# A change to a kernel

A Trainium2 kernel in Tile for eight cores. Each change is traced through the code before it is run; then its result is given, and at the end why.

## The inputs

From the reference program:

~~~python
kernel_name = 'mk_flamingo_gated_d2_seqx_r8_4fc3f5'
~~~

The reference program's inputs, by name, type and shape, before any split over the cores:

~~~text
x: bfloat16 [16, 128, 128]
ctx_1024: bfloat16 [16, 120, 128]
g_xattn: bfloat16 [2]
g_ffn: bfloat16 [2]
L0_xattn_Wq: bfloat16 [128, 128]
L0_xattn_bq: bfloat16 [128]
L0_xattn_Wk: bfloat16 [128, 128]
L0_xattn_bk: bfloat16 [128]
L0_xattn_Wv: bfloat16 [128, 128]
L0_xattn_bv: bfloat16 [128]
L0_xattn_Wo: bfloat16 [128, 128]
L0_xattn_bo: bfloat16 [128]
L0_ffn_norm_scale: bfloat16 [128]
L0_ffn_wg: bfloat16 [128, 16]
L0_ffn_bg: bfloat16 [16]
L0_ffn_w1: bfloat16 [16, 128, 256]
L0_ffn_b1: bfloat16 [16, 256]
L0_ffn_w2: bfloat16 [16, 128, 128]
L0_ffn_b2: bfloat16 [16, 128]
L1_xattn_Wq: bfloat16 [128, 128]
L1_xattn_bq: bfloat16 [128]
L1_xattn_Wk: bfloat16 [128, 128]
L1_xattn_bk: bfloat16 [128]
L1_xattn_Wv: bfloat16 [128, 128]
L1_xattn_bv: bfloat16 [128]
L1_ffn_W_exp: bfloat16 [128, 512]
L1_ffn_b_exp: bfloat16 [512]
L1_ffn_up_weights: bfloat16 [9, 256, 2, 2]
L1_ffn_up_bias: bfloat16 [512]
L1_ffn_down_weights: bfloat16 [9, 256, 2, 2]
L1_ffn_W_con: bfloat16 [512, 128]
L1_ffn_b_con: bfloat16 [128]
L1_ffn_down_bias: bfloat16 [128]
~~~

## The kernel

This version passes the check below.

~~~python
import math
import numpy as np
import ml_dtypes
import concourse.bass as bass
from concourse import mybir
ACTF = mybir.ActivationFunctionType
ALU = mybir.AluOpType
AX = mybir.AxisListType
F32 = mybir.dt.float32
BF16 = mybir.dt.bfloat16
CORES = ("core_a", "core_b", "hbm")
S, M, D, E = 128, 120, 128, 16
EPS = 1e-5
BIG = 3.0e38
def input_shard_spec():
    return {"x": (CORES, None, None), "ctx_1024": (CORES, None, None)}
C_ID = 0
C_MASK = 128
C_EROW = 132
C_N = 136
def _consts():
    c = np.zeros((128, C_N), np.float32)
    p = np.arange(128)
    c[p, C_ID + p] = 1
    for i in range(4):
        c[:, C_MASK + i] = (p % 32) // 8 == i
        c[:, C_EROW + i] = p % 32 == i
    return c.astype(ml_dtypes.bfloat16)
def _sel():
    z = np.zeros((128, 18, 128), np.float32)
    p = np.arange(128)
    for k in range(7):
        lo = 2 ** k
        n, c = p // (2 * lo), p // lo % 2
        if k < 4:
            z[n[c == 0], 2 * k, p[c == 0]] = 1
            z[n[c == 1], 2 * k + 1, p[c == 1]] = 1
        else:
            z[c * 2 ** (6 - k) + n, 4 + k, p] = 1
        z[2 * (p % lo) + c, 11 + k, p] = 1
    return z.reshape(128, 18 * 128).astype(ml_dtypes.bfloat16)
def kernel(tc, ins, outs):
    nc = tc.nc
    out = outs[0]
    cst = nc.inline_tensor(_consts(), name="ctab")
    csel = nc.inline_tensor(_sel(), name="ctab2")
    kclamp = 1.702 * 7.0 / (1.0 + math.exp(-1.702 * 7.0))
    with (
        tc.manual_schedule(),
        tc.tile_pool(name="w", bufs=1) as w,
        tc.tile_pool(name="a", bufs=1) as a,
        tc.tile_pool(name="ps", bufs=1, space=bass.MemoryType.PSUM) as ps,
    ):
        def prep(shape=(128, 512), dt=F32, tag="prep"):
            return ps.tile(list(shape), dt, name=tag, bufs=2 if tag in ("big0", "big1") else 1)
        def small(b, shape=(128, 512), dt=F32):
            return ps.tile(list(shape), dt, name=f"small{b}", bufs=1)
        def big(b, shape=(128, 512)):
            return ps.tile(list(shape), F32, name=f"big{b}", bufs=2)
        def sb(b, shape, dt, name, bufs=1):
            return a.tile(list(shape), dt, name=f"{name}_{b}", bufs=bufs)
        def tile(name, shape, dt=BF16):
            return w.tile(list(shape), dt, name=name)
        def load(t, src, eng=nc.sync):
            eng.dma_start(out=t, in_=src)
        row = lambda n: ins[n].rearrange("(r d) -> r d", d=128)
        colv = lambda n: ins[n].rearrange("(r p) -> p r", p=128)
        x_in = tile("x_in", [128, 2, 128])
        ct = tile("ct", [128, C_N])
        wk, wq, wv, wo = [tile(n, [128, 128]) for n in ("wk", "wq", "wv", "wo")]
        ctx = tile("ctx", [128, 2, 128])
        cols = tile("cols", [128, 14])
        brow = tile("brow", [1, 3, 128])
        gat = tile("gat", [128, 4])
        wg = tile("wg", [128, 16])
        bg = tile("bg", [128, 16])
        w1 = tile("w1", [128, E, 256])
        w2 = tile("w2", [128, E, 128])
        b2 = tile("b2", [16, 128])
        zs = tile("zs", [128, 18, 128])
        ut = tile("ut", [64, 16 * 127])
        dt_ = tile("dt_", [128, 1016])
        uv = tile("uv", [128, 2, 2, 4])
        dv = tile("dv", [128, 2, 2, 4])
        wexp = tile("wexp", [128, 512])
        wcon = tile("wcon", [128, 4, 128])
        wq1, wk1, wv1 = [tile(n, [128, 128]) for n in ("wq1", "wk1", "wv1")]
        brow2 = tile("brow2", [2, 128])
        upw = ins["L1_ffn_up_weights"].rearrange("k q a b -> k (q a b)")
        dnw = ins["L1_ffn_down_weights"].rearrange("k q a b -> k (q a b)")
        uoff = [16 * (2 ** k - 1) for k in range(7)]
        doff = [sum(2 ** (9 - q) for q in range(k)) for k in range(7)]
        w1d = ins["L0_ffn_w1"].rearrange("e h d -> h e d")
        ones = tile("ones", [128, 128])
        nc.vector.memset(ones[:], 1.0)
        hot = tile("hot", [128, 512])
        nc.gpsimd.memset(hot[:], 1.0)
        def heat(n, cols=512, tag="spare"):
            heater = prep((128, 512), F32, tag)
            for _ in range(n):
                nc.tensor.matmul(heater[:, 0:cols], hot[:, 0:128], hot[:, 0:cols], start=True, stop=True)
        load(x_in[:], ins["x"].rearrange("b s d -> s b d"))
        load(ct[:], cst[:, :])
        load(wk[:], ins["L0_xattn_Wk"][:, :])
        load(ctx[:M], ins["ctx_1024"].rearrange("b s d -> s b d"))
        load(wq[:], ins["L0_xattn_Wq"][:, :])
        load(cols[:, 1:2], colv("L0_xattn_bk"))
        load(cols[:, 0:1], colv("L0_xattn_bq"))
        load(wv[:], ins["L0_xattn_Wv"][:, :])
        load(wo[:], ins["L0_xattn_Wo"][:, :])
        load(wk1[:], ins["L1_xattn_Wk"][:, :])
        load(wq1[:], ins["L1_xattn_Wq"][:, :])
        load(cols[:, 4:5], colv("L1_xattn_bk"))
        load(cols[:, 3:4], colv("L1_xattn_bq"))
        load(gat[:, 0:2], ins["g_xattn"].rearrange("(a e) -> a e", a=1).broadcast_to([128, 2]))
        load(gat[:, 2:4], ins["g_ffn"].rearrange("(a e) -> a e", a=1).broadcast_to([128, 2]))
        load(cols[:, 13:14], colv("L0_xattn_bv"))
        load(brow[:, 1], row("L0_xattn_bo"))
        load(wv1[:], ins["L1_xattn_Wv"][:, :])
        load(brow[:, 2], row("L1_xattn_bv"))
        for t in range(2):
            load(uv[:, t], upw[7 + t].rearrange("(n o f) -> o n f", n=2, f=4))
        for t in range(2):
            load(dv[:, t], dnw[7 + t].rearrange("(n o f) -> o n f", n=2, f=4))
        zsd = csel[:, :].rearrange("p (z q) -> p z q", q=128)
        def up_load(k, eng):
            f = 4 * 2 ** k
            nn = 2 ** (6 - k)
            for c in range(2 if k >= 4 else 1):
                load(ut[c * nn:c * nn + nn, uoff[k]:uoff[k] + 4 * f].rearrange("n (j f) -> n j f", j=4)[:, :, 0:f - c],
                     upw[k].rearrange("(j n f) -> n j f", j=4, f=f)[:, :, c:f], eng)
        load(cols[:, 2:3], colv("L0_ffn_norm_scale"))
        b1z = tile("b1z", [128, 256])
        nc.vector.memset(b1z[:], 0.0)
        for c in range(2):
            load(b1z[64 * c:64 * c + 16], ins["L0_ffn_b1"][:, :])
        load(wg[:], ins["L0_ffn_wg"][:, :])
        load(bg[:], ins["L0_ffn_bg"].rearrange("(a e) -> a e", a=1).broadcast_to([128, 16]))
        load(w1[:, 0:4], w1d[:, 0:4])
        load(w1[:, 4:10], w1d[:, 4:10])
        load(zs[0:64, 0:11], zsd[0:64, 0:11])
        for k in (0, 1, 4, 5):
            up_load(k, nc.sync)
        load(w1[:, 10:16], w1d[:, 10:16])
        load(b2[:], ins["L0_ffn_b2"][:, :])
        load(w2[:], ins["L0_ffn_w2"].rearrange("e h d -> h e d"))
        def down_load(k, eng):
            r = 2 ** k
            nn = 2 ** (8 - k)
            load(dt_[0:2 * r, doff[k]:doff[k] + 2 * nn].rearrange("r (n f) -> r n f", n=nn),
                 dnw[k].rearrange("(n r f) -> r n f", n=nn, f=2), eng)
        load(wexp[:], ins["L1_ffn_W_exp"][:, :])
        load(zs[:, 11:18], zsd[:, 11:18])
        for k in range(7):
            down_load(k, nc.sync)
        load(cols[:, 9:13], colv("L1_ffn_b_exp"))
        load(wcon[:], ins["L1_ffn_W_con"].rearrange("(j o) d -> o j d", j=4))
        load(cols[:, 5:9], colv("L1_ffn_up_bias"))
        load(brow2[0:1], row("L1_ffn_b_con"))
        load(brow2[1:2], row("L1_ffn_down_bias"))
        mhalf = tile("mhalf", [128, 2], F32)
        nc.vector.memset(mhalf[:], -0.5)
        epsv = tile("epsv", [128, 2], F32)
        nc.vector.memset(epsv[:, 0:1], EPS)
        nc.vector.memset(epsv[:, 1:2], EPS * EPS / (1.0 + EPS))
        onef = tile("onef", [128, 1], F32)
        nc.vector.memset(onef[:], 1.0)
        warm = tile("warm", [128, 4], F32)
        nc.scalar.activation(warm[:, 0:1], mhalf[:, 0:1], ACTF.Exp)
        negm = [tile(f"negm{b}", [128, 4, 32]) for b in range(2)]
        lpad = [tile(f"lpad{b}", [128, 20], F32) for b in range(2)]
        vaug = [tile(f"vaug{b}", [128, E, 9]) for b in range(2)]
        for b in range(2):
            nc.gpsimd.memset(negm[b][:], 0.0)
            nc.gpsimd.memset(vaug[b][:], 1.0)
            nc.gpsimd.memset(lpad[b][:], BIG)
        for k in (6, 3):
            up_load(k, nc.gpsimd)
        def transpose(outp, in_, k=128):
            nc.tensor.transpose(outp, in_, ct[:k, C_ID:C_ID + k])
        def ln_stats(b, xt, tag, n=1):
            st = sb(b, [128, 6], F32, "st" + tag)
            mv = sb(b, [128, 2], F32, "mv" + tag)
            v = sb(b, [128, n], F32, "v" + tag)
            nc.vector.bn_stats(st[:], xt)
            nc.vector.bn_aggr(mv[:], st[:])
            nc.vector.tensor_tensor(v[:], mv[:, 1:2].broadcast_to([128, n]), epsv[:, 0:n], ALU.add)
            return mv, v
        def rpow(b, v, tag, n=1):
            r = sb(b, [128, n], F32, "r" + tag)
            nc.gpsimd.tensor_tensor(r[:], v[:], mhalf[:, 0:n], ALU.pow)
            return r
        def center(b, xt, mv, r, tag):
            xn = sb(b, [128, 128], BF16, "xn" + tag)
            nc.vector.tensor_scalar(xn[:], xt, mv[:, 0:1], r, op0=ALU.subtract, op1=ALU.mult)
            return xn
        def tsmall(b, t):
            p = small(b, (128, 128), BF16)
            transpose(p[:], t[:])
            return p
        x1, base, x2, x3 = [None] * 2, [None] * 2, [None] * 2, [None] * 2
        wT = tile("wT", [128, 4, 128])
        vec = tile("vec", [128, 3], F32)
        ctxT = tile("ctxT", [128, 2, M])
        kbd = [tile(f"kbd{b}", [128, 4, M]) for b in range(2)]
        tg = tile("tg", [128, 4], F32)
        mask = ct[:, C_MASK:C_MASK + 4].unsqueeze(2).broadcast_to([128, 4, M])
        mv, v, r1, xn1, xnT, qT = [None] * 2, [None] * 2, [None] * 2, [None] * 2, [None] * 2, [None] * 2
        for b in range(2):
            mv[b], v[b] = ln_stats(b, x_in[:, b], "1")
            r1[b] = rpow(b, v[b], "1")
        heat(6, 512)
        pw = prep((128, 128), BF16)
        transpose(pw[:], wk[:])
        nc.vector.tensor_copy(wT[:, 0], pw[:])
        for b in range(2):
            xn1[b] = center(b, x_in[:, b], mv[b], r1[b][:], "1")
        pc = prep((128, 2, 128), BF16, "big1")
        for b in range(2):
            nc.tensor.transpose(pc[:, b, 0:M], ctx[:M, b], ct[:M, C_ID:C_ID + M])
        nc.scalar.copy(ctxT[:], pc[:, :, 0:M])
        p = tsmall(0, xn1[0])
        xnT[0] = sb(0, [128, 128], BF16, "xnT")
        nc.scalar.copy(xnT[0][:], p[:])
        pw = prep((128, 128), BF16)
        transpose(pw[:], wq[:])
        nc.scalar.copy(wT[:, 1], pw[:])
        pk = prep((128, 2, M), F32, "big1")
        nc.tensor.matmul(pk[:], wT[:, 0], ctxT[:], start=True, stop=True)
        p = tsmall(1, xn1[1])
        xnT[1] = sb(1, [128, 128], BF16, "xnT")
        nc.scalar.copy(xnT[1][:], p[:])
        nc.vector.tensor_copy(vec[:, 0:2], cols[:, 0:2])
        nc.vector.scalar_tensor_tensor(kbd[0][:], pk[:, 0].unsqueeze(1).broadcast_to([128, 4, M]), vec[:, 1:2], mask,
                                       op0=ALU.add, op1=ALU.mult)
        kT1 = tile("kT1", [128, M])
        nc.scalar.activation(kT1[:], pk[:, 1], ACTF.Identity, bias=vec[:, 1:2])
        up_load(2, nc.gpsimd)
        nc.gpsimd.tensor_tensor(kbd[1][:], kT1[:].unsqueeze(1).broadcast_to([128, 4, M]), mask, ALU.mult)
        def query_mm(b):
            pq = small(b, (128, 128))
            nc.tensor.matmul(pq[:], wT[:, 1], xnT[b][:], start=True, stop=True)
            return pq
        def query(b, pq):
            qT[b] = sb(b, [128, 128], BF16, "qT")
            nc.vector.tensor_scalar(qT[b][:], pq[:], vec[:, 0:1], 8.0 ** -0.5, op0=ALU.add, op1=ALU.mult)
        def max_mm(b, j, tag):
            rr = slice(32 * j, 32 * j + 32)
            s1 = prep((128, 4, M), F32, tag)
            nc.tensor.matmul(s1[:].rearrange("p i k -> p (i k)"), qT[b][rr], kbd[b][rr].rearrange("p i k -> p (i k)"),
                             start=True, stop=True)
            return s1
        def max_red(b, j, s1):
            nc.vector.tensor_reduce(negm[b][:, j, 0:4], s1[:], axis=AX.X, op=ALU.max, negate=True)
        nT, pT = [None] * 2, [None] * 2
        def max_t(b, eng):
            pn = tsmall(b, negm[b][:].rearrange("p j c -> p (j c)").unsqueeze(1)[:, 0])
            nT[b] = sb(b, [128, 128], BF16, "nT")
            (nc.scalar.copy if eng else nc.vector.tensor_copy)(nT[b][:], pn[:])
            pT[b] = sb(b, [128, 4, 4, 128], BF16, "pT")
        def prob_mm(b, js, tags):
            s2 = [prep((128, 512), F32, t) for t in tags]
            for i in range(4):
                for j, s in zip(js, s2):
                    rr = slice(32 * j, 32 * j + 32)
                    o = s[:M, i * 128:i * 128 + 128]
                    nc.tensor.matmul(o, kbd[b][rr, i], qT[b][rr], start=True, stop=False)
                    nc.tensor.matmul(o, ct[rr, C_EROW + i:C_EROW + i + 1].broadcast_to([32, M]), nT[b][rr],
                                     start=False, stop=True)
            return s2
        def prob_exp(b, j, s):
            nc.scalar.activation(pT[b][:M, j].rearrange("p i q -> p (i q)"), s[:M], ACTF.Exp)
        po = [None] * 2
        def pv_mm(b, hs):
            if hs[0] == 0:
                po[b] = small(b, (128, E, 9))
            for h in hs:
                nc.tensor.matmul(po[b][:, h], pT[b][:M, h // 4, h % 4], vaug[b][:M, h], start=True, stop=True)
        obs = [None] * 2
        def attn_o(b):
            rec = sb(b, [128, E], F32, "rec")
            nc.vector.reciprocal(rec[:], po[b][:, :, 8])
            ob = obs[b] = sb(b, [128, E, 8], BF16, "ob")
            nc.vector.tensor_tensor(ob[:], po[b][:, :, 0:8], rec[:].unsqueeze(2).broadcast_to([128, E, 8]), ALU.mult)
        def attn_w(b, fill):
            pot = attn_w1(b)
            fill()
            return attn_w2(b, pot)
        def attn_w1(b):
            pot = small(b, (128, 128), BF16)
            transpose(pot[:], obs[b][:].rearrange("p h d -> p (h d)"))
            return pot
        def attn_w2(b, pot):
            oT = sb(b, [128, 128], BF16, "oT")
            nc.vector.tensor_copy(oT[:], pot[:])
            px = small(b, (128, 128))
            nc.tensor.matmul(px[:], oT[:], wT[:, 3], start=True, stop=True)
            return px
        def attn_x(b, px):
            x1[b] = tile(f"x1_{b}", [128, 128], F32)
            nc.vector.scalar_tensor_tensor(x1[b][:], px[:], tg[:, 0:1], xr[:, b], op0=ALU.mult, op1=ALU.add)
        ident4 = ct[:, C_ID:C_ID + 128].unsqueeze(1).broadcast_to([128, 4, 128])
        cu = tile("cu", [128, 2, 2, 2, 2])
        cd = tile("cd", [128, 2, 2, 2, 2])
        dgu = tile("dgu", [128, 4, 4, 128])
        dgd = tile("dgd", [128, 4, 4, 128])
        def diag_u(j, eng):
            eng.tensor_tensor(dgu[:, j], ident4,
                              cu[:, j // 2, j % 2].rearrange("p a b -> p (a b)").unsqueeze(2).broadcast_to([128, 4, 128]),
                              ALU.mult)
        def diag_d(i, eng):
            eng.tensor_tensor(dgd[:, i], ident4,
                              cd[:, i // 2, i % 2].rearrange("p a b -> p (a b)").unsqueeze(2).broadcast_to([128, 4, 128]),
                              ALU.mult)
        def coef_up():
            for j1 in range(2):
                for j0 in range(2):
                    nc.gpsimd.tensor_tensor(
                        cu[:, j1, j0],
                        uv[:, 1].rearrange("p i0 (i1 c) -> p c i1 i0", c=2)[:, j1],
                        uv[:, 0].rearrange("p n (i0 c) -> p n c i0", c=2)[:, j1, j0].unsqueeze(1).broadcast_to([128, 2, 2]),
                        ALU.mult)
        fu = [None, None]
        fuo = [8 * (2 ** k - 1) for k in range(7)]
        fus = tile("fus", [128, 1016])
        def sel_up(ks):
            if ks[0] == 0:
                fu[0], fu[1] = bank((128, 504)), bank()
            for k in ks:
                nn, lo = 2 ** (6 - k), 2 ** k
                dst = fu[1][:, 0:512] if k == 6 else fu[0][:, fuo[k]:fuo[k] + 8 * lo]
                if k >= 4:
                    src = ut[0:2 * nn, uoff[k]:uoff[k] + 16 * lo].rearrange("n (j r w c) -> n c j w r", j=4, w=2, c=2)
                    nc.tensor.matmul(dst.rearrange("p (j w r) -> p j w r", j=4, w=2), zs[0:2 * nn, 4 + k], src[:, 0],
                                     start=True, stop=True)
                    continue
                src = ut[0:nn, uoff[k]:uoff[k] + 16 * lo].rearrange("n (j r w c) -> n c j w r", j=4, w=2, c=2)
                for c in range(2):
                    nc.tensor.matmul(dst.rearrange("p (j w r) -> p j w r", j=4, w=2), zs[0:nn, 2 * k + c], src[:, c],
                                     start=(c == 0), stop=(c == 1))
        xn2T = [tile(f"xn2T{b}", [128, 128]) for b in range(2)]
        gT = [tile(f"gT{b}", [16, 128]) for b in range(2)]
        gbc = [tile(f"gbc{b}", [128, E, 128]) for b in range(2)]
        mv2, r2 = [None] * 2, [None] * 2
        b2s = tile("b2s", [16, 128])
        def moe_const():
            nc.vector.tensor_scalar(vec[:, 2:3], cols[:, 2:3], (1.0 + EPS) ** -0.5, None, op0=ALU.mult)
            nc.vector.tensor_scalar(tgs[:], tg[:, 2:3], gscale, None, op0=ALU.mult)
            nc.scalar.activation(b2s[:], b2[:], ACTF.Copy, scale=1.0 / gscale)
            b1o = b1z[64:80, 1:256:2]
            nc.vector.tensor_scalar(b1o, b1o, 1.0, None, op0=ALU.add)
        v2s = [None] * 2
        def ln2_ops(b):
            st = sb(b, [128, 6], F32, "st2")
            mv2[b] = sb(b, [128, 2], F32, "mv2")
            v2 = v2s[b] = sb(b, [128, 2], F32, "v2")
            r2[b] = sb(b, [128, 2], F32, "r2")
            nc.vector.bn_stats(st[:], x1[b][:])
            yield
            nc.vector.bn_aggr(mv2[b][:], st[:])
            yield
            nc.vector.tensor_tensor(v2[:], mv2[b][:, 1:2].broadcast_to([128, 2]), epsv[:], ALU.add)
            nc.gpsimd.tensor_tensor(r2[b][:, 1:2], v2[:, 1:2], mhalf[:, 0:1], ALU.pow)
        def ln2_a(b):
            for _ in ln2_ops(b):
                pass
            return v2s[b]
        def ln2_p(b, v2):
            nc.gpsimd.tensor_tensor(r2[b][:, 0:1], v2[:, 0:1], mhalf[:, 0:1], ALU.pow)
        def ln2_b(b):
            xn = center(b, x1[b][:], mv2[b], r2[b][:, 1:2], "2")
            return tsmall(b, xn)
        def ln2_c(b, p, eng):
            if eng:
                nc.scalar.activation(xn2T[b][:], p[:], ACTF.Copy, scale=vec[:, 2:3])
            else:
                nc.vector.tensor_scalar(xn2T[b][:], p[:], vec[:, 2:3], None, op0=ALU.mult)
        nmx, sel, th = [None] * 2, [None] * 2, [None] * 2
        def router_l(b):
            pl = small(b, (128, 16))
            nc.tensor.matmul(pl[:], xn2T[b][:], wg[:], start=True, stop=True)
            return pl
        mx = [None] * 2
        def router_a(b, pl):
            lp = lpad[b]
            nc.vector.tensor_tensor(lp[:, 0:16], pl[:], bg[:], ALU.add)
            yield
            mx[b] = sb(b, [128, 8], F32, "mx")
            nc.vector.max(mx[b][:], lp[:])
            yield
            nmx[b] = sb(b, [128, 1], F32, "nmx")
            nc.vector.tensor_scalar(nmx[b][:], mx[b][:, 4:5], -0.5, None, op0=ALU.mult)
        def router_s(b):
            lp = lpad[b]
            rep = sb(b, [128, 20], F32, "rep")
            nc.vector.match_replace(rep[:], mx[b][:], lp[:], -BIG)
            sel[b] = sb(b, [128, 16], F32, "sel")
            nc.vector.tensor_tensor(sel[b][:], rep[:, 0:16], lp[:, 0:16], ALU.not_equal)
        def router_t(b):
            th[b] = sb(b, [128, 16], F32, "th")
            nc.scalar.activation(th[b][:], lpad[b][:, 0:16], ACTF.Tanh, bias=nmx[b][:], scale=0.5)
        def router_c(b, pg):
            nc.vector.tensor_copy(gT[b][:], pg[:])
            gscr = nc.dram_tensor(f"gscr{b}", [16, 128], BF16)
            nc.sync.dma_start(out=gscr[:, :], in_=gT[b][:])
            nc.sync.dma_start(out=gbc[b][:], in_=gscr[:, :].rearrange("(a e) t -> a e t", a=1).broadcast_to([128, 16, 128]))
        def ffn_base(b):
            ln2_p(b, v2s[b])
            k = sb(b, [128, 3], F32, "bk")
            nc.gpsimd.tensor_tensor(k[:, 0:1], r2[b][:, 0:1], tg[:, 2:3], ALU.mult)
            nc.gpsimd.tensor_tensor(k[:, 1:2], k[:, 0:1], onef[:], ALU.add)
            nc.gpsimd.tensor_tensor(k[:, 2:3], k[:, 0:1], mv2[b][:, 0:1], ALU.mult)
            base[b] = tile(f"base{b}", [128, 128], F32)
            nc.gpsimd.tensor_scalar(base[b][:], x1[b][:], k[:, 1:2], k[:, 2:3], op0=ALU.mult, op1=ALU.subtract)
        py, vs = [None] * 2, [[None] * 4 for _ in range(2)]
        hs, sas, ubs = {}, {}, {}
        cycle = ["big1", "big1", "spare", "prep", "big0", "big0"]
        turn = [0]
        def bank(shape=(128, 512), dt=F32):
            turn[0] += 1
            return prep(shape, dt, cycle[(turn[0] - 1) % 6])
        def h_bias(b, q):
            hs[b, q] = [bank(), bank()]
            for c, h in enumerate(hs[b, q]):
                o = C_ID + 64 * c + 4 * q
                nc.tensor.matmul(h[:], b1z[64 * c:64 * c + 64, c:256:2],
                                 ct[64 * c:64 * c + 64, o:o + 4].unsqueeze(2).broadcast_to([64, 4, 128]),
                                 start=True, stop=False)
        def h_mm(b, q, c):
            for ei in range(4):
                nc.tensor.matmul(hs[b, q][c][:, ei * 128:ei * 128 + 128], w1[:, 4 * q + ei, c:256:2], xn2T[b][:],
                                 start=False, stop=(ei == 3))
        def h_all(b, q):
            h_bias(b, q)
            for c in range(2):
                h_mm(b, q, c)
        lscale = kclamp / 8.0
        gscale = 1.0 / (1.702 * lscale)
        tgs = tile("tgs", [128, 1], F32)
        def silu(b, q):
            sas[b, q] = sb(b, [128, 2, 512], BF16, "sa", 4)
            nc.scalar.activation(sas[b, q][:, 0], hs[b, q][0][:], ACTF.Silu, scale=1.702)
        def lin(b, q):
            nc.scalar.activation(sas[b, q][:, 1], hs[b, q][1][:], ACTF.Copy, scale=lscale)
        def glu_ops(b, q):
            cl = sb(b, [128, 2, 512], BF16, "cl", 2)
            nc.vector.tensor_scalar(cl[:], sas[b, q][:], -6.0 * lscale, kclamp, op0=ALU.max, op1=ALU.min)
            yield
            yield
            vs[b][q] = sb(b, [128, 512], BF16, "v", 4)
            nc.vector.tensor_tensor(vs[b][q][:], cl[:, 0], cl[:, 1], ALU.mult)
        def glu(b, q):
            for _ in glu_ops(b, q):
                pass
        def moe_y0(b):
            py[b] = small(b, (128, 128))
            nc.tensor.matmul(py[b][:], gT[b][:], b2s[:], start=True, stop=False)
        ss = {}
        def moe_s(b, q, eng=nc.vector):
            ss[b, q] = sb(b, [128, 512], BF16, "s", 4)
            eng.tensor_tensor(ss[b, q][:], vs[b][q][:], gbc[b][:, 4 * q:4 * q + 4].rearrange("p e t -> p (e t)"), ALU.mult)
        def moe_y(b, q, last=False):
            for ei in range(4):
                nc.tensor.matmul(py[b][:], ss[b, q][:, ei * 128:ei * 128 + 128], w2[:, 4 * q + ei],
                                 start=False, stop=(last and ei == 3))
        def moe_x(b):
            x2[b] = tile(f"x2_{b}", [128, 128])
            nc.vector.scalar_tensor_tensor(x2[b][:], py[b][:], tgs[:], base[b][:], op0=ALU.mult, op1=ALU.add)
        gcur = [None]
        def path_up(ks):
            for k in ks:
                lo = 2 ** k
                t = tile(f"g{k}", [128, 4, 2, lo])
                g = fus[:, 0:8].rearrange("p (j l) -> p j l", j=4) if k == 1 else gcur[0]
                nc.gpsimd.tensor_tensor(
                    t[:], fus[:, fuo[k]:fuo[k] + 8 * lo].rearrange("p (j w l) -> p j w l", j=4, w=2),
                    g.unsqueeze(2).broadcast_to([128, 4, 2, lo]), ALU.mult)
                gcur[0] = t[:].rearrange("p j w l -> p j (w l)")
        gbs = [None] * 2
        def router_ops(b):
            dn = sb(b, [128, 16], F32, "dn")
            nc.vector.tensor_scalar(dn[:], th[b][:], -1.0, 1.0, op0=ALU.mult, op1=ALU.add)
            nu = sb(b, [128, 16], F32, "nu")
            nc.vector.scalar_tensor_tensor(nu[:], th[b][:], 1.0, sel[b][:], op0=ALU.add, op1=ALU.mult)
            rd = sb(b, [128, 16], F32, "rd")
            nc.vector.reciprocal(rd[:], dn[:])
            yield
            gs = sb(b, [128, 16], F32, "gs")
            sm = sb(b, [128, 1], F32, "sm")
            nc.vector.scalar_tensor_tensor(gs[:], nu[:], 1.0, rd[:], op0=ALU.mult, op1=ALU.mult, accum_out=sm[:])
            yield
            rs = sb(b, [128, 1], F32, "rs")
            nc.vector.reciprocal(rs[:], sm[:])
            yield
            gbs[b] = sb(b, [128, 16], BF16, "gb")
            nc.vector.tensor_scalar(gbs[b][:], gs[:], rs[:], None, op0=ALU.mult)
        def weave(*gens):
            gens = list(gens)
            while gens:
                for g in list(gens):
                    if next(g, gens) is gens:
                        gens.remove(g)
        def router_b2(b):
            pg = small(b, (16, 128), BF16)
            transpose(pg[:], gbs[b][:])
            return pg
        def h_group(b, q):
            h_all(b, q)
            silu(b, q)
            lin(b, q)
        k1 = tile("k1", [128, 2, M])
        cq = tile("cq", [128, 2, M], F32)
        wqc = tile("wqc", [128, 128])
        wqm = tile("wqm", [128, 1], F32)
        wqj = tile("wqj", [128, 128])
        v1 = tile("v1", [128, 2, 128])
        AT = tile("AT", [128, 128])
        kq = tile("kq", [128, 1], F32)
        kqb = tile("kqb", [128, 1])
        wv1T = tile("wv1T", [128, 128])
        def l1_center():
            nc.scalar.activation(wqj[:], wq1[:], ACTF.Copy, scale=-1.0 / 128, accum_out=wqm[:])
            nc.scalar.activation(wqc[:], wq1[:], ACTF.Identity, bias=wqm[:])
        def l1_kv_a():
            ps_ = small(0, (128, 132))
            pa, pb = ps_[:, 0:128], ps_[:, 128:132]
            nc.tensor.matmul(pa, wk1[:], wqc[:], start=True, stop=True)
            nc.tensor.matmul(pb[:, 0:1], wqc[:], cols[:, 4:5], start=True, stop=True)
            nc.tensor.matmul(pb[:, 1:2], wk1[:], cols[:, 3:4], start=True, stop=True)
            nc.scalar.copy(AT[:], pa)
            nc.scalar.copy(kq[:], pb[:, 0:1])
            nc.scalar.copy(kqb[:], pb[:, 1:2])
        def l1_kv_t():
            pvt = small(1, (128, 128), BF16)
            transpose(pvt[:], wv1[:])
            nc.scalar.copy(wv1T[:], pvt[:])
        def l1_k_mm():
            pk1 = prep((128, 2, 256), F32, "big0")
            nc.tensor.matmul(pk1[:, 0, 0:2 * M], AT[:], ctxT[:].rearrange("p b k -> p (b k)"), start=True, stop=True)
            nc.tensor.matmul(pk1[:, 1, 0:2 * M], kqb[:].broadcast_to([128, 128]),
                             ctxT[:].rearrange("p b k -> p (b k)"), start=True, stop=True)
            nc.scalar.activation(k1[:].rearrange("p b k -> p (b k)"), pk1[:, 0, 0:2 * M], ACTF.Identity, bias=kq[:])
            nc.scalar.copy(cq[:].rearrange("p b k -> p (b k)"), pk1[:, 1, 0:2 * M])
        def l1_v_mm():
            pv1 = prep((128, 2, 128), F32, "big0")
            for b in range(2):
                nc.tensor.matmul(pv1[:M, b], ones[0:1, 0:M], brow[:, 2], start=True, stop=False)
                nc.tensor.matmul(pv1[:M, b], ctxT[:, b], wv1T[:], start=False, stop=True)
            nc.scalar.copy(v1[:M], pv1[:M])
        fds = tile("fds", [128, 1016])
        fdo = [sum(2 ** (9 - q) for q in range(k)) for k in range(7)]
        def sel_down():
            fd = [bank((128, 512)), bank((128, 504))]
            for k in range(7):
                r, nn = 2 ** k, 2 ** (8 - k)
                dst = fd[0][:, 0:512] if k == 0 else fd[1][:, fdo[k] - 512:fdo[k] - 512 + 2 * nn]
                nc.tensor.matmul(dst, zs[0:2 * r, 11 + k], dt_[0:2 * r, doff[k]:doff[k] + 2 * nn], start=True, stop=True)
            return fd
        hcur = [fds[:, fdo[6]:fdo[6] + 8]]
        def path_down(ks):
            for k in ks:
                nn = 2 ** (8 - k)
                t = tile(f"h{k}", [128, nn, 2])
                nc.gpsimd.tensor_tensor(
                    t[:], fds[:, fdo[k]:fdo[k] + 2 * nn].rearrange("p (n c) -> p n c", c=2),
                    hcur[0].unsqueeze(2).broadcast_to([128, nn, 2]), ALU.mult)
                hcur[0] = t[:].rearrange("p n c -> p (n c)")
        def coef_down():
            d7 = dv[:, 0].rearrange("p n (w c) -> p w n c", w=2)
            d8 = dv[:, 1].rearrange("p n (w c) -> p w n c", w=2)
            for i1 in range(2):
                nc.gpsimd.tensor_tensor(cd[:, i1], d7, d8[:, i1].unsqueeze(3).broadcast_to([128, 2, 2, 2]), ALU.mult)
        wup = tile("wup", [128, 4, 128])
        wdn = tile("wdn", [128, 4, 128])
        ubias = tile("ubias", [128, 4])
        wexpT = tile("wexpT", [128, 4, 128])
        PT = tile("PT", [128, 4, 128])
        wc = tile("wc", [128, 4, 128])
        gb_ = tile("gb_", [128, 4], F32)
        pet = [None]
        def fold_up_t_mm():
            pe = pet[0] = bank((128, 4, 128), BF16)
            for j in range(4):
                transpose(pe[:, j], wexp[:, j * 128:j * 128 + 128])
        def fold_up_a():
            pp_ = bank((128, 4, 128))
            pgb = bank((128, 4))
            for j in range(4):
                nc.tensor.matmul(pp_[:, j], gcur[0][:, j], wexpT[:, j], start=True, stop=True)
                nc.tensor.matmul(pgb[:, j:j + 1], gcur[0][:, j], cols[:, 9 + j:10 + j], start=True, stop=True)
            return pp_, pgb
        def fold_up_b(js):
            if js[0] == 0:
                pwu[0] = bank()
            for j in js:
                nc.tensor.matmul(pwu[0][:], PT[:, j], dgu[:, j].rearrange("p i o -> p (i o)"),
                                 start=(j == 0), stop=(j == 3))
        def fold_up_c():
            tb = tile("tb", [128, 4, 4], F32)
            nc.gpsimd.tensor_tensor(tb[:], cu[:].rearrange("p a b c d -> p (c d) (a b)"),
                                    gb_[:].unsqueeze(1).broadcast_to([128, 4, 4]), ALU.mult)
            t1 = tile("tb1", [128, 4, 2], F32)
            nc.gpsimd.tensor_tensor(t1[:], tb[:, :, 0:2], tb[:, :, 2:4], ALU.add)
            t2 = tile("tb2", [128, 4], F32)
            nc.gpsimd.tensor_tensor(t2[:], t1[:, :, 0], t1[:, :, 1], ALU.add)
            nc.gpsimd.tensor_tensor(ubias[:], t2[:], cols[:, 5:9], ALU.add)
        pwc, pwu = [None], [None]
        def fold_down_a(js):
            if js[0] == 0:
                pwc[0] = bank((128, 4, 128))
            for j in js:
                for i in range(4):
                    nc.tensor.matmul(pwc[0][:, j], dgd[:, i, j], wcon[:, i], start=(i == 0), stop=(i == 3))
        def fold_down_b():
            pwd = bank((128, 4, 128))
            h = hcur[0].rearrange("p (j i) -> p j i", j=4)
            for j in range(4):
                nc.tensor.matmul(pwd[:, j], h[:, j], wc[:, j], start=True, stop=True)
            return pwd
        B2 = range(2)
        st3 = [None] * 2
        psc, pr, ssum = [None] * 2, [None] * 2, [None] * 2
        st4 = [None] * 2
        def l1_scores(b, xT):
            psc[b] = small(b, (128, M))
            nc.tensor.matmul(psc[b][:], xT[:], k1[:, b], start=True, stop=True)
        def l1_xT(b, p):
            xT = sb(b, [128, 128], BF16, "xT3")
            nc.vector.tensor_copy(xT[:], p[:])
            return xT
        def l1_stats(b):
            st = sb(b, [128, 6], F32, "st3")
            nc.vector.bn_stats(st[:], x2[b][:])
            yield
            mv = sb(b, [128, 2], F32, "mv3")
            nc.vector.bn_aggr(mv[:], st[:])
            yield
            v = sb(b, [128, 1], F32, "v3")
            nc.vector.tensor_tensor(v[:], mv[:, 1:2], epsv[:, 0:1], ALU.add)
            vs3[b] = v
        vs3 = [None] * 2
        def l1_r(b):
            st3[b] = rpow(b, vs3[b], "3")
        scr, nm1 = [None] * 2, [None] * 2
        def l1_sc(b):
            scr[b] = sb(b, [128, M], F32, "scr")
            nc.vector.scalar_tensor_tensor(scr[b][:], psc[b][:], st3[b][:], cq[:, b], op0=ALU.mult, op1=ALU.add)
            yield
            nm1[b] = sb(b, [128, 1], F32, "nm")
            nc.vector.tensor_reduce(nm1[b][:], scr[b][:], axis=AX.X, op=ALU.max, negate=True)
        def l1_exp(b):
            pr[b] = sb(b, [128, M], BF16, "pr")
            ssum[b] = sb(b, [128, 1], F32, "ssum")
            nc.scalar.activation(pr[b][:], scr[b][:], ACTF.Exp, bias=nm1[b][:], accum_out=ssum[b][:])
        def l1_out_t(b):
            pp = small(b, (128, 128), BF16)
            transpose(pp[:M], pr[b][:])
            return pp
        prT, rg1 = [None] * 2, [None] * 2
        def l1_prT(b, pp):
            prT[b] = sb(b, [128, 128], BF16, "prT")
            nc.vector.tensor_copy(prT[b][:M], pp[:M])
        def l1_rg(b):
            rs = sb(b, [128, 1], F32, "rs1")
            nc.vector.reciprocal(rs[:], ssum[b][:])
            yield
            rg1[b] = sb(b, [128, 1], F32, "rg")
            nc.vector.tensor_scalar(rg1[b][:], rs[:], tg[:, 1:2], None, op0=ALU.mult)
        def l1_out_mm(b):
            pos = small(b, (128, 128))
            nc.tensor.matmul(pos[:], prT[b][:M], v1[:M, b], start=True, stop=True)
            return pos
        mv4, v4 = [None] * 2, [None] * 2
        def l1_x(b, pos):
            x3[b] = tile(f"x3_{b}", [128, 128], F32)
            nc.vector.scalar_tensor_tensor(x3[b][:], pos[:], rg1[b][:], x2[b][:], op0=ALU.mult, op1=ALU.add)
            yield
            st = sb(b, [128, 6], F32, "st4")
            nc.vector.bn_stats(st[:], x3[b][:])
            yield
            mv4[b] = sb(b, [128, 2], F32, "mv4")
            nc.vector.bn_aggr(mv4[b][:], st[:])
            yield
            v4[b] = sb(b, [128, 1], F32, "v4")
            nc.vector.tensor_tensor(v4[b][:], mv4[b][:, 1:2], epsv[:, 0:1], ALU.add)
        def l1_r4(b):
            st4[b] = rpow(b, v4[b], "4")
        every = [tile(f"every{b}", [128, 8, 128]) for b in B2]
        mine = [tile(f"mine{b}", [128, 128]) for b in B2]
        ubT = tile("ubT", [128, 128])
        nc.gpsimd.memset(ubT[:], 0.0)
        ph, gl = [None] * 2, [None] * 2
        def ffn_bias():
            pu = bank((4, 128), BF16)
            transpose(pu[:], ubias[:])
            return pu
        def ffn_up0(b):
            ph[b] = bank()
            nc.tensor.matmul(ph[b][:], ubT[:], ct[:, C_ID:C_ID + 4].unsqueeze(2).broadcast_to([128, 4, 128]),
                             start=True, stop=False)
        def ffn_n(b):
            return center(b, x3[b][:], mv4[b], st4[b][:], "4")
        def ffn_xT(b, p):
            xT = sb(b, [128, 128], BF16, "xT4")
            nc.vector.tensor_copy(xT[:], p[:])
            return xT
        def ffn_up(b, xT):
            for i in range(4):
                nc.tensor.matmul(ph[b][:, i * 128:i * 128 + 128], wup[:, i], xT[:], start=False, stop=(i == 3))
        def ffn_gelu(b):
            gl[b] = sb(b, [128, 4, 128], BF16, "gl")
            nc.scalar.activation(gl[b][:].rearrange("p i t -> p (i t)"), ph[b][:], ACTF.Gelu)
        def ffn_down_mm(b):
            pf = small(b, (128, 128))
            nc.tensor.matmul(pf[:], ones[0:2, 0:128], brow2[:], start=True, stop=False)
            for i in range(4):
                nc.tensor.matmul(pf[:], gl[b][:, i], wdn[:, i], start=False, stop=(i == 3))
            return pf
        def ffn_down_x(b, pf):
            nc.vector.scalar_tensor_tensor(mine[b][:], pf[:], tg[:, 3:4], x3[b][:], op0=ALU.mult, op1=ALU.add)
        pq0 = query_mm(0)
        pq1 = query_mm(1)
        query(0, pq0)
        query(1, pq1)
        heat(2)
        s = {}
        for j, t in enumerate(("big0", "big0", "big1", "big1")):
            s[0, j] = max_mm(0, j, t)
        max_red(0, 0, s[0, 0])
        max_red(0, 1, s[0, 1])
        pw = prep((128, 2, 128), BF16)
        transpose(pw[:, 0], wv[:])
        transpose(pw[:, 1], wo[:])
        nc.scalar.copy(wT[:, 2:4], pw[:])
        heat(2, 512, "small1")
        s[1, 0] = max_mm(1, 0, "big0")
        pv = prep((128, 2, 128), F32)
        for b in range(2):
            nc.tensor.matmul(pv[:M, b], ctxT[:, b], wT[:, 2], start=True, stop=True)
        for b in range(2):
            nc.scalar.copy(vaug[b][:M, :, 0:8], pv[:M, b].rearrange("p (h d) -> p h d", d=8))
        max_red(0, 2, s[0, 2])
        s[1, 1] = max_mm(1, 1, "big0")
        nc.scalar.activation(tg[:], gat[:], ACTF.Tanh)
        pb = prep((128, 128), F32, "spare")
        nc.tensor.matmul(pb[:], cols[:, 13:14].broadcast_to([128, 128]), wT[:, 3], start=True, stop=False)
        nc.tensor.matmul(pb[:], ones[0:1, 0:128], brow[:, 1], start=False, stop=True)
        max_red(0, 3, s[0, 3])
        tgo = tile("tgo", [128, 128], F32)
        xr = tile("xr", [128, 2, 128], F32)
        heat(1, 512, "small1")
        s[1, 2] = max_mm(1, 2, "big1")
        nc.scalar.activation(tgo[:], pb[:], ACTF.Copy, scale=tg[:, 0:1])
        for b in range(2):
            nc.gpsimd.tensor_tensor(xr[:, b], tgo[:], x_in[:, b], ALU.add)
        max_red(1, 0, s[1, 0])
        max_t(0, 1)
        l1_center()
        heat(1, 256, "small1")
        s[1, 3] = max_mm(1, 3, "big1")
        e0 = prob_mm(0, (0, 1), ("spare", "prep"))
        max_red(1, 1, s[1, 1])
        e0 += prob_mm(0, (2, 3), ("big0", "big0"))
        for j in range(2):
            prob_exp(0, j, e0[j])
        l1_kv_a()
        heat(1, 512, "small1")
        max_red(1, 2, s[1, 2])
        max_red(1, 3, s[1, 3])
        max_t(1, 0)
        heat(1, 512, "big1")
        e1 = prob_mm(1, (0, 1), ("big1", "big1"))
        for j in range(2, 4):
            prob_exp(0, j, e0[j])
        pv_mm(0, range(0, 8))
        pv_mm(0, range(8, 16))
        e1 += prob_mm(1, (2, 3), ("spare", "prep"))
        for j in range(4):
            prob_exp(1, j, e1[j])
        l1_kv_t()
        l1_k_mm()
        nc.scalar.activation(warm[:, 1:2], mhalf[:, 0:1], ACTF.Silu)
        coef_up()
        for j in range(4):
            diag_u(j, nc.gpsimd)
        coef_down()
        diag_d(0, nc.gpsimd)
        moe_const()
        attn_o(0)
        heat(1, 512, "big0")
        px0 = attn_w(0, lambda: heat(1, 512, "big0"))
        heat(1, 256, "big0")
        pv_mm(1, range(16))
        l1_v_mm()
        turn[0] = 0
        h_bias(0, 0)
        attn_x(0, px0)
        v20 = ln2_a(0)
        diag_d(1, nc.gpsimd)
        diag_d(2, nc.gpsimd)
        attn_o(1)
        pot1 = attn_w1(1)
        heat(2, 512, "big0")
        p = ln2_b(0)
        ln2_c(0, p, 0)
        pl0 = router_l(0)
        h_mm(0, 0, 0)
        px1 = attn_w2(1, pot1)
        attn_x(1, px1)
        silu(0, 0)
        h_mm(0, 0, 1)
        weave(ln2_ops(1), router_a(0, pl0))
        router_t(0)
        router_s(0)
        lin(0, 0)
        h_group(0, 1)
        sel_up(range(7))
        heat(1, 512, "small1")
        p = ln2_b(1)
        ln2_c(1, p, 1)
        nc.scalar.copy(fus[:, 0:504], fu[0][:])
        weave(router_ops(0), glu_ops(0, 0))
        h_bias(0, 2)
        for c in range(2):
            h_mm(0, 2, c)
        pl1 = router_l(1)
        silu(0, 2)
        lin(0, 2)
        pg0 = router_b2(0)
        weave(router_a(1, pl1))
        router_t(1)
        router_c(0, pg0)
        router_s(1)
        nc.scalar.copy(fus[:, 504:1016], fu[1][:])
        path_up(range(1, 7))
        diag_d(3, nc.gpsimd)
        h_group(0, 3)
        weave(router_ops(1), glu_ops(0, 1))
        h_group(1, 0)
        pg1 = router_b2(1)
        glu(0, 2)
        router_c(1, pg1)
        ffn_base(0)
        ffn_base(1)
        glu(0, 3)
        h_group(1, 1)
        glu(1, 0)
        h_group(1, 2)
        glu(1, 1)
        h_group(1, 3)
        moe_s(0, 1, nc.gpsimd)
        fold_up_t_mm()
        glu(1, 2)
        nc.scalar.copy(wexpT[:], pet[0][:])
        fd = sel_down()
        nc.scalar.copy(fds[:, 512:1016], fd[1][:])
        nc.scalar.copy(fds[:, 0:512], fd[0][:])
        glu(1, 3)
        moe_y0(0)
        for q in (2, 3, 0):
            moe_s(0, q)
            moe_y(0, q)
        moe_y(0, 1, True)
        moe_x(0)
        path_down((5, 4, 3))
        pp_, pgb = fold_up_a()
        nc.scalar.copy(gb_[:], pgb[:])
        nc.scalar.copy(PT[:], pp_[:])
        nc.scalar.activation(warm[:, 2:3], mhalf[:, 0:1], ACTF.Exp)
        p = tsmall(0, x2[0])
        moe_s(1, 0)
        g = l1_stats(0)
        next(g)
        xT0 = l1_xT(0, p)
        moe_s(1, 1)
        next(g)
        moe_s(1, 2)
        next(g, 0)
        moe_s(1, 3)
        l1_scores(0, xT0)
        moe_y0(1)
        for q in range(4):
            moe_y(1, q, q == 3)
        fold_down_a((0, 1))
        l1_r(0)
        path_down((2, 1))
        fold_up_c()
        moe_x(1)
        p = tsmall(1, x2[1])
        fold_down_a((2, 3))
        weave(l1_sc(0), l1_stats(1))
        xT1 = l1_xT(1, p)
        l1_exp(0)
        nc.scalar.copy(wc[:], pwc[0][:])
        l1_scores(1, xT1)
        l1_r(1)
        path_down((0,))
        fold_up_b((0, 1))
        pu = ffn_bias()
        nc.scalar.copy(ubT[0:4], pu[:])
        pp0 = l1_out_t(0)
        fold_up_b((2, 3))
        nc.scalar.copy(wup[:].rearrange("p j o -> p (j o)"), pwu[0][:])
        l1_prT(0, pp0)
        weave(l1_rg(0))
        pos0 = l1_out_mm(0)
        weave(l1_sc(1))
        l1_exp(1)
        weave(l1_x(0, pos0))
        l1_r4(0)
        pwd = fold_down_b()
        nc.scalar.copy(wdn[:], pwd[:])
        nc.scalar.activation(warm[:, 3:4], mhalf[:, 0:1], ACTF.Gelu)
        ffn_up0(0)
        ffn_up0(1)
        pp1 = l1_out_t(1)
        l1_prT(1, pp1)
        weave(l1_rg(1))
        pos1 = l1_out_mm(1)
        xn40 = ffn_n(0)
        g = l1_x(1, pos1)
        next(g)
        p = tsmall(0, xn40)
        next(g)
        xT0 = ffn_xT(0, p)
        weave(g)
        l1_r4(1)
        ffn_up(0, xT0)
        ffn_gelu(0)
        xn41 = ffn_n(1)
        p = tsmall(1, xn41)
        xT1 = ffn_xT(1, p)
        pf0 = ffn_down_mm(0)
        ffn_up(1, xT1)
        ffn_gelu(1)
        ffn_down_x(0, pf0)
        pf1 = ffn_down_mm(1)
        ffn_down_x(1, pf1)
        od = out.rearrange("(r t) (u v) d -> t r u (v d)", t=2, v=8)
        with tc.collective(replica_groups=[list(range(8))], shared_outs=[every[0][:], every[1][:]], sems=2) as cc:
            incs = []
            for b in B2:
                incs.append(cc.remote_dma_broadcast_einops(every[b][:], mine[b][:], remote_sem=cc.sems[b],
                                                           repeat="R (u v) f -> S (R u) v f", sizes={"v": 8}))
            for b in B2:
                cc.wait_inc(cc.sems[b], incs[b], acquire=[every[b][:]])
        for b in B2:
            nc.sync.dma_start(out=od[b], in_=every[b][:].rearrange("p v d -> p (v d)"))
~~~

## The check

Each version is built for the chip and then run in the instruction-level simulator with its race detector on. The run must end, and the outputs must be finite and agree with the reference within bounds. A version can fail by a data race, a semaphore race, a deadlock, NaN or inf, wrong values, a read of memory that it has not written, or a refusal by the build. The simulator fills memory that was never written with NaN and refuses most reads of bytes that still belong to an earlier tile. Tile gives a tile its slot at its first write; tiles of one tag take their slots in the order in which the code first writes them, while other ready work may be reordered; a deadlock over slots is found when the kernel is built.

## Change 1, to the kernel above

~~~diff
--- before.py
+++ after.py
@@ -819,6 +819,7 @@
         p = ln2_b(1)
         ln2_c(1, p, 1)
         nc.scalar.copy(fus[:, 0:504], fu[0][:])
+        ffn_base(0)
         weave(router_ops(0), glu_ops(0, 0))
         h_bias(0, 2)
         for c in range(2):
@@ -833,15 +834,14 @@
         router_s(1)
         nc.scalar.copy(fus[:, 504:1016], fu[1][:])
         path_up(range(1, 7))
-        diag_d(3, nc.gpsimd)
         h_group(0, 3)
         weave(router_ops(1), glu_ops(0, 1))
         h_group(1, 0)
         pg1 = router_b2(1)
         glu(0, 2)
         router_c(1, pg1)
-        ffn_base(0)
         ffn_base(1)
+        diag_d(3, nc.gpsimd)
         glu(0, 3)
         h_group(1, 1)
         glu(1, 0)
@@ -857,50 +857,54 @@
         nc.scalar.copy(fds[:, 0:512], fd[0][:])
         glu(1, 3)
         moe_y0(0)
+        pp_, pgb = fold_up_a()
+        nc.scalar.copy(gb_[:], pgb[:])
+        nc.scalar.copy(PT[:], pp_[:])
+        nc.scalar.activation(warm[:, 2:3], mhalf[:, 0:1], ACTF.Exp)
+        fold_down_a((0, 1))
         for q in (2, 3, 0):
             moe_s(0, q)
             moe_y(0, q)
         moe_y(0, 1, True)
         moe_x(0)
-        path_down((5, 4, 3))
-        pp_, pgb = fold_up_a()
-        nc.scalar.copy(gb_[:], pgb[:])
-        nc.scalar.copy(PT[:], pp_[:])
-        nc.scalar.activation(warm[:, 2:3], mhalf[:, 0:1], ACTF.Exp)
+        path_down((5, 4, 3, 2, 1))
+        fold_up_c()
+        fold_down_a((2, 3))
         p = tsmall(0, x2[0])
-        moe_s(1, 0)
+        fold_up_b((0, 1))
         g = l1_stats(0)
         next(g)
+        moe_s(1, 0)
+        next(g)
         xT0 = l1_xT(0, p)
+        next(g, 0)
         moe_s(1, 1)
-        next(g)
         moe_s(1, 2)
-        next(g, 0)
         moe_s(1, 3)
         l1_scores(0, xT0)
         moe_y0(1)
-        for q in range(4):
-            moe_y(1, q, q == 3)
-        fold_down_a((0, 1))
+        for q in range(3):
+            moe_y(1, q)
+        fold_up_b((2, 3))
+        moe_y(1, 3, True)
+        nc.scalar.copy(wc[:], pwc[0][:])
+        nc.scalar.copy(wup[:].rearrange("p j o -> p (j o)"), pwu[0][:])
         l1_r(0)
-        path_down((2, 1))
-        fold_up_c()
+        path_down((0,))
         moe_x(1)
+        pu = ffn_bias()
+        nc.scalar.copy(ubT[0:4], pu[:])
         p = tsmall(1, x2[1])
-        fold_down_a((2, 3))
+        ffn_up0(0)
+        ffn_up0(1)
         weave(l1_sc(0), l1_stats(1))
         xT1 = l1_xT(1, p)
         l1_exp(0)
-        nc.scalar.copy(wc[:], pwc[0][:])
         l1_scores(1, xT1)
         l1_r(1)
-        path_down((0,))
-        fold_up_b((0, 1))
-        pu = ffn_bias()
-        nc.scalar.copy(ubT[0:4], pu[:])
+        pwd = fold_down_b()
+        nc.scalar.copy(wdn[:], pwd[:])
         pp0 = l1_out_t(0)
-        fold_up_b((2, 3))
-        nc.scalar.copy(wup[:].rearrange("p j o -> p (j o)"), pwu[0][:])
         l1_prT(0, pp0)
         weave(l1_rg(0))
         pos0 = l1_out_mm(0)
@@ -908,30 +912,29 @@
         l1_exp(1)
         weave(l1_x(0, pos0))
         l1_r4(0)
-        pwd = fold_down_b()
-        nc.scalar.copy(wdn[:], pwd[:])
         nc.scalar.activation(warm[:, 3:4], mhalf[:, 0:1], ACTF.Gelu)
-        ffn_up0(0)
-        ffn_up0(1)
+        heat(2, 512, cycle[turn[0] % 6])
         pp1 = l1_out_t(1)
         l1_prT(1, pp1)
         weave(l1_rg(1))
         pos1 = l1_out_mm(1)
-        xn40 = ffn_n(0)
         g = l1_x(1, pos1)
         next(g)
+        next(g)
+        xn40 = ffn_n(0)
         p = tsmall(0, xn40)
         next(g)
-        xT0 = ffn_xT(0, p)
         weave(g)
         l1_r4(1)
+        xT0 = ffn_xT(0, p)
+        heat(2, 512, cycle[turn[0] % 6])
         ffn_up(0, xT0)
         ffn_gelu(0)
         xn41 = ffn_n(1)
         p = tsmall(1, xn41)
         xT1 = ffn_xT(1, p)
+        ffn_up(1, xT1)
         pf0 = ffn_down_mm(0)
-        ffn_up(1, xT1)
         ffn_gelu(1)
         ffn_down_x(0, pf0)
         pf1 = ffn_down_mm(1)
~~~

### Trace

1. The diff, in order.
 - `ffn_base(0)` moves up, before `weave(router_ops(0), ...)`. It writes `r2[0]` column 0, `bk_0` and `base0` on gpsimd.
 - `diag_d(3)` moves behind `ffn_base(1)`. It writes `dgd[:, 3]`.
 - `fold_up_a`, the `gb_`/`PT` copies, the Exp warm and `fold_down_a((0, 1))` move before the `moe_y(0, q)` loop.
 - `path_down` is regrouped. `fold_up_c`, `fold_up_b`, the `wc`/`wup` copies, `ffn_bias`, `ffn_up0` and `fold_down_b` move earlier.
 - Two `heat(2, 512, cycle[turn[0] % 6])` calls are added.
 - `l1_stats`/`l1_x` steps, `ffn_n`, `ffn_xT` and `ffn_up(1)` are reordered.

2. Does the early `ffn_base(0)` have its inputs? It needs `v2s[0]`, `mv2[0]`, `x1[0]`, `tg`, `mhalf` and `onef`. `ln2_a(0)` drained the whole generator right after `attn_x(0, px0)`, and `tg` comes from the Tanh long before. `ln2_p` writes `r2[:, 0:1]`, while `center` reads `r2[:, 1:2]`; the bytes are disjoint. `moe_x(0)` still reads `base[0]` later. This closes.

3. `diag_d(3)`: its only reader is `fold_down_a`, which takes `dgd[:, i, j]` for i = 0..3 on its first call. That call follows `glu(1, 3)` and `moe_y0(0)`, after `diag_d(3)` in the text. `cd` comes from `coef_down()`, earlier still. The write precedes the read.

4. Bank turns from `turn[0] = 0`: h(0,0) is big1, big1; h(0,1) spare, prep; `sel_up` big0, big0; h(0,2) big1, big1; h(0,3) spare, prep; h(1,0) big0, big0; h(1,1) big1, big1; h(1,2) spare, prep; h(1,3) big0, big0, which makes turn 18. `pet` is big1, `fd` is big1 and spare: turn 21. Next, `pp_` is prep, `pgb` big0, `pwc` big0 (24), `pwu` big1 (25), `pu` big1 (26), `ph[0]` spare (27), `ph[1]` prep (28), `pwd` big0 (29).

5. Are the earlier holders done? `pp_` follows h(1,2)'s second bank, read by `lin(1, 2)`. `pgb` and `pwc` follow h(1,3), read by `silu` and `lin`. `pwu` follows `pet`, copied to `wexpT`. `pu` follows `fd[0]`, copied to `fds`. `ph[0]` follows `fd[1]`, also copied. `ph[1]` follows `pp_`, copied to `PT`. `pwd` follows `pgb`, copied to `gb_`. Every last reader stands earlier in the text, so no slot wait points forward and no cycle forms.

6. Could the new heaters strike the open `ph` groups? At both calls turn is 29, and 29 % 6 = 5, which gives big0. The first heater follows `pwc`, already copied to `wc`; the second follows `pwd`, copied to `wdn` before it. `ph` lives in spare and prep, so its groups survive.

7. Open accumulations: `py[0]` in small0 stays open over `fold_up_a` and `fold_down_a`; `py[1]` in small1 over `fold_up_b((2, 3))`; `pwu` in big1 over `moe_y` and `l1_scores`. The Trainium skill's PSUM page says a first matmul clears written bits only within its own bank. All of these are separate banks. Within `pwc`, each j finishes i = 0..3 before the next j starts, so cleared bits cost no data.

8. Data of the folds: `fold_up_a` reads `gcur[0]`, g6 after `path_up(range(1, 7))`, and `wexpT`. `fold_up_c` reads `gb_`, copied before. `ffn_bias` reads `ubias` after `fold_up_c`; the `ubT` copy precedes both `ffn_up0`. `path_down` still runs 5,4,3,2,1 and then 0, so `fold_down_b` sees `hcur[0]` of 512 columns. `wc` is copied after `fold_down_a((2, 3))`, and `wup` after j = 3.

9. Generators: `l1_stats(0)` has two yields; the calls `next`, `next`, `next(g, 0)` run it out, so `vs3[0]` exists for `l1_r(0)`. `l1_x(1)` has three yields: three `next` calls, then `weave(g)` writes `v4[1]` before `l1_r4(1)`. `ffn_n(0)` uses `st4[0]`, set earlier by `l1_r4(0)`.

10. Small banks: `tsmall(0, xn40)` follows `pos0`, read by `l1_x(0)`. `pf0` follows the `xT0` copy. `tsmall(1, xn41)` follows `pos1`, read by the first step of `l1_x(1)`. Putting `ffn_up(1)` before `pf0` touches only prep.

11. Weighing: arithmetic is unchanged, no new operand kind appears, and every moved reader keeps its writer ahead of it. The riskiest access is the heat between `ffn_up0` and `ffn_up`; 29 % 6 = 5 sends it to big0, clear of both `ph` banks. The forecast is a pass.

Verdict before the run: it passes the check (chance of passing: 92 in 100).

### Result

The version passed the check.

## Why change 1 passed

A near version deadlocked:

~~~text
concourse.bass_interp.DeadlockException: Deadlock detected!
Tile spare_1062 (needed by I-1063, InstMatmult from kernel.py::101) is waiting for a slot of tag 'spare' (without tag= or offset=, a tile's tag is its name) of pool 'ps' (bufs=1); all of that tag's slots are held by spare_1005.
If the tiles on a line above must be live at the same time, raise bufs= for their tag or give some of them another tag.
Core 0, ins I-1064, InstMatmult from kernel.py::101 deadlocked waiting for instruction I-1063, InstMatmult from kernel.py::101 to start in instruction I-1064
[cut]
~~~

From that version to this one:

~~~diff
--- before.py
+++ after.py
@@ -914,5 +914,5 @@
         l1_r4(0)
         nc.scalar.activation(warm[:, 3:4], mhalf[:, 0:1], ACTF.Gelu)
-        heat(2, 512, "spare")
+        heat(2, 512, cycle[turn[0] % 6])
         pp1 = l1_out_t(1)
         l1_prT(1, pp1)
@@ -928,5 +928,5 @@
         l1_r4(1)
         xT0 = ffn_xT(0, p)
-        heat(2, 512, "spare")
+        heat(2, 512, cycle[turn[0] % 6])
         ffn_up(0, xT0)
         ffn_gelu(0)
~~~

The riskiest place is the pair of added heaters, because each needs a PSUM slot while `ph[0]` and `ph[1]` are open. Counting `bank()` calls from `turn[0] = 0`, `ph[0]` is turn 27 (`spare`), `ph[1]` is turn 28 (`prep`) and `pwd` is turn 29 (`big0`). At both heaters `cycle[turn[0] % 6]` is `cycle[5]`, `big0`. That tag has two slots: `pwc` has been copied to `wc` and `pwd` to `wdn`, both earlier in the code, so a slot can be freed.

In the near version both calls named "spare", a tag with one slot. The message says `spare_1062`, needed by I-1063, waits while `spare_1005` holds the slot. I-1063 and I-1064 both come from kernel.py::101, the matmul line in `heat`, so they are the two matmuls of the first added `heat`. By the count above, `ph[0]` is the only `spare` tile whose last reader has not yet been issued there, so `spare_1005` is `ph[0]`. `ph[0]` is released only after `ffn_gelu(0)`, which needs `ffn_up(0, xT0)`, and those matmuls stand behind the heater in the code. The kernel's `tc.manual_schedule()` holds TensorE in that order; the message shows I-1064 waiting for I-1063 to start. The heater waits for a release that comes behind it.

The deciding rule, that a tile waits while its tag's slots are all held, is shown by the message; the order comes from the code.

On a chip. No chip run of this version is shown, and a pass in the simulator leaves that open.

The trace in hindsight. The forecast was right. Step 6 decided it, with step 4's count behind it: turn 29 at both heaters, 29 % 6 = 5, `big0`, while `ph` sits in spare and prep. Step 5 rests on the slot rule that matters, that no wait may point forward to a later reader that needs what stands behind the wait on its engine; the near version breaks exactly that. Step 6 put the danger as heaters that "strike" the open groups; the near run shows that the same clash ends in a slot deadlock. The pass settles, for the simulator, the earlier folds, the `pwu` group held open over `moe_y`, and the split generators. No step rested on left-out lines.

To carry over. When filler matmuls take a tile of a PSUM tag, count the tag's live tiles there, and check that the last reader of the slot's holder is issued before the filler and needs nothing that stands behind the filler on its engine.
